# Second-layer expert weights: earlier loads into freed attention buffers, and a new order of weight splitting and routing on ScalarE and TensorE

A Trainium2 kernel in raw Bass, reviewed for correctness before it was run.

## The reference

~~~python
import numpy as np
import jax
import jax.numpy as jnp
def _softmax(x, axis=-1):
    return jax.nn.softmax(x, axis=axis)
def _gelu(x):
    return jax.nn.gelu(x, approximate=True)
def _silu(x):
    return jax.nn.silu(x)
def _sigmoid(x):
    return jax.nn.sigmoid(x)
def _layernorm(x, axis=-1, eps=1e-05):
    m = jnp.mean(x, axis=axis, keepdims=True)
    v = jnp.var(x, axis=axis, keepdims=True)
    return (x - m) / jnp.sqrt(v + eps)
def _scatter_add(tgt, idx, src, axis=0):
    return tgt.at[idx].add(src)
def _segment_sum(src, seg, n):
    return jax.ops.segment_sum(src, seg, n)
kernel_name = 'mk_xattn_ffn_d2_seqx_r4_05dbab'
def setup_inputs(seed: int=0):
    np.random.seed(seed)
    _w = jnp.asarray
    def _rec_inputs():
        import jax
        import jax.numpy as jnp
        _rk = jax.random.key(seed)
        x = 7.22e-05 + 1 * jax.random.normal(jax.random.fold_in(_rk, 1), (4, 512, 256), jnp.float32)
        _lenS = 512 - jax.random.randint(jax.random.fold_in(_rk, 7), (4,), 0, max(1, 512 // 4) + 1, jnp.int32)
        _lenS2 = 1024 - jax.random.randint(jax.random.fold_in(_rk, 8), (4,), 0, max(1, 1024 // 4) + 1, jnp.int32)
        _ctx_1024P = jax.random.normal(jax.random.fold_in(_rk, 11), (4, 16, 256), jnp.float32)
        _ctx_1024c = jax.random.dirichlet(jax.random.fold_in(_rk, 511), 0.3 * jnp.ones((16,), jnp.float32), (4, 1024))
        _ctx_1024t = jnp.einsum('bsk,bkd->bsd', _ctx_1024c, _ctx_1024P)
        _ctx_1024t = _ctx_1024t * jax.lax.rsqrt(jnp.mean(jnp.square(_ctx_1024t)) + 1e-12) * 0.953939
        ctx_1024 = -0.000514642 + 1.00011 * (_ctx_1024t + 0.3 * jax.random.normal(jax.random.fold_in(_rk, 611), (4, 1024, 256), jnp.float32))
        _validS = jnp.arange(512)[None, :] < _lenS[:, None]
        _validS2 = jnp.arange(1024)[None, :] < _lenS2[:, None]
        _causal = jnp.tril(jnp.ones((512, 512), dtype=bool))
        mask_BxSxS2_bf1 = jnp.ones((4, 512, 1024), dtype=bool)
        return (x, ctx_1024, mask_BxSxS2_bf1)
    x, ctx_1024, mask_BxSxS2_bf1 = _rec_inputs()
    def _L0_xattn_setup():
        import jax, jax.numpy as jnp
        import numpy as np
        B, L_ENC, L_DEC, D = (16, 128, 128, 256)
        key = jax.random.key(seed)
        k1, k2, k3, k4, k5, k6 = jax.random.split(key, 6)
        encoder_hc = jax.random.normal(k1, (B, L_ENC, D), dtype=jnp.float32)
        decoder_hq = jax.random.normal(k2, (B, L_DEC, D), dtype=jnp.float32)
        w_sim = jax.random.normal(k3, (3 * D,), dtype=jnp.float32) * 0.02
        b_sim = jax.random.normal(k4, (1,), dtype=jnp.float32) * 0.02
        W_qv = jax.random.normal(k5, (4 * D, D), dtype=jnp.float32) * 0.02
        b_qv = jax.random.normal(k6, (D,), dtype=jnp.float32) * 0.02
        return {'encoder_hc': encoder_hc, 'decoder_hq': decoder_hq, 'w_sim': w_sim, 'b_sim': b_sim, 'W_qv': W_qv, 'b_qv': b_qv}
    _L0_xattn_all = _L0_xattn_setup()
    _L0_xattn_in = {k: v for k, v in _L0_xattn_all.items() if k in ('w_sim', 'b_sim', 'W_qv', 'b_qv')}
    del _L0_xattn_all
    def _L0_ffn_setup():
        import jax, jax.numpy as jnp
        import numpy as np
        B, S, D = (2, 512, 256)
        DFF = 512
        E_FFN = 8
        E_ZERO = 4
        E_TOT = E_FFN + E_ZERO
        TOP_K = 2
        key = jax.random.key(seed)
        k1, k2, k3, k4 = jax.random.split(key, 4)
        x = jax.random.normal(k1, (B, S, D), dtype=jnp.float32)
        gate_w = jax.random.normal(k2, (E_TOT, D), dtype=jnp.float32) * (1.0 / np.sqrt(D))
        expert_bias = jnp.zeros((E_TOT,), dtype=jnp.float32)
        w1 = jax.random.normal(k3, (E_FFN, DFF, D), dtype=jnp.float32) * (1.0 / np.sqrt(D))
        w2 = jax.random.normal(k4, (E_FFN, D, DFF), dtype=jnp.float32) * (1.0 / np.sqrt(DFF))
        return {'x': x, 'gate_w': gate_w, 'expert_bias': expert_bias, 'w1': w1, 'w2': w2}
    _L0_ffn_all = _L0_ffn_setup()
    _L0_ffn_in = {k: v for k, v in _L0_ffn_all.items() if k in ('gate_w', 'expert_bias', 'w1', 'w2')}
    del _L0_ffn_all
    def _L1_xattn_setup():
        import jax, jax.numpy as jnp
        import numpy as np
        DIM = 256
        HEAD_DIM = 64
        NUM_HEADS = DIM // HEAD_DIM
        SCALE = HEAD_DIM ** (-0.5)
        key = jax.random.key(seed)
        k_x, k_ctx, k_wq, k_wkv, k_wo = jax.random.split(key, 5)
        B, N, M = (2, 512, 512)
        x = jax.random.normal(k_x, (B, N, DIM), dtype=jnp.float32)
        context = jax.random.normal(k_ctx, (B, M, DIM), dtype=jnp.float32)
        mask = jnp.ones((B, N, M), dtype=bool)
        s = DIM ** (-0.5)
        Wq = jax.random.normal(k_wq, (DIM, DIM), dtype=jnp.float32) * s
        Wkv = jax.random.normal(k_wkv, (DIM, 2 * DIM), dtype=jnp.float32) * s
        Wo = jax.random.normal(k_wo, (DIM, DIM), dtype=jnp.float32) * s
        return {'x': x, 'context': context, 'mask': mask, 'Wq': Wq, 'Wkv': Wkv, 'Wo': Wo}
    _L1_xattn_all = _L1_xattn_setup()
    _L1_xattn_in = {k: v for k, v in _L1_xattn_all.items() if k in ('Wq', 'Wkv', 'Wo')}
    del _L1_xattn_all
    def _L1_ffn_setup():
        import jax, jax.numpy as jnp
        import numpy as np
        TOP_K = 2
        LN_EPS = 1e-05
        B, S, H, E, F = (2, 512, 256, 8, 1024)
        def _layernorm(x, w, b):
            mu = jnp.mean(x, axis=-1, keepdims=True)
            var = jnp.mean(jnp.square(x - mu), axis=-1, keepdims=True)
            return (x - mu) * jax.lax.rsqrt(var + LN_EPS) * w + b
        key = jax.random.key(seed)
        ks = jax.random.split(key, 6)
        x = jax.random.normal(ks[0], (B, S, H), dtype=jnp.float32)
        Wg = jax.random.normal(ks[1], (H, E), dtype=jnp.float32) * 0.02
        alpha = jax.random.normal(ks[2], (E,), dtype=jnp.float32)
        ln_w = jnp.ones((E, H), dtype=jnp.float32)
        ln_b = jnp.zeros((E, H), dtype=jnp.float32)
        fc1_w = jax.random.normal(ks[3], (E, H, F), dtype=jnp.float32) * 0.02
        fc1_b = jnp.zeros((E, F), dtype=jnp.float32)
        fc2_w = jax.random.normal(ks[4], (E, F, H), dtype=jnp.float32) * 0.02
        fc2_b = jnp.zeros((E, H), dtype=jnp.float32)
        return {'x': x, 'Wg': Wg, 'alpha': alpha, 'ln_w': ln_w, 'ln_b': ln_b, 'fc1_w': fc1_w, 'fc1_b': fc1_b, 'fc2_w': fc2_w, 'fc2_b': fc2_b}
    _L1_ffn_all = _L1_ffn_setup()
    _L1_ffn_in = {k: v for k, v in _L1_ffn_all.items() if k in ('Wg', 'alpha', 'ln_w', 'ln_b', 'fc1_w', 'fc1_b', 'fc2_w', 'fc2_b')}
    del _L1_ffn_all
    return {'x': x, 'ctx_1024': ctx_1024, 'mask_BxSxS2_bf1': mask_BxSxS2_bf1, 'L0_xattn_w_sim': _L0_xattn_in['w_sim'], 'L0_xattn_b_sim': _L0_xattn_in['b_sim'], 'L0_xattn_W_qv': _L0_xattn_in['W_qv'], 'L0_xattn_b_qv': _L0_xattn_in['b_qv'], 'L0_ffn_gate_w': _L0_ffn_in['gate_w'], 'L0_ffn_expert_bias': _L0_ffn_in['expert_bias'], 'L0_ffn_w1': _L0_ffn_in['w1'], 'L0_ffn_w2': _L0_ffn_in['w2'], 'L1_xattn_Wq': _L1_xattn_in['Wq'], 'L1_xattn_Wkv': _L1_xattn_in['Wkv'], 'L1_xattn_Wo': _L1_xattn_in['Wo'], 'L1_ffn_Wg': _L1_ffn_in['Wg'], 'L1_ffn_alpha': _L1_ffn_in['alpha'], 'L1_ffn_ln_w': _L1_ffn_in['ln_w'], 'L1_ffn_ln_b': _L1_ffn_in['ln_b'], 'L1_ffn_fc1_w': _L1_ffn_in['fc1_w'], 'L1_ffn_fc1_b': _L1_ffn_in['fc1_b'], 'L1_ffn_fc2_w': _L1_ffn_in['fc2_w'], 'L1_ffn_fc2_b': _L1_ffn_in['fc2_b']}
def reference(x, ctx_1024, mask_BxSxS2_bf1, L0_xattn_w_sim, L0_xattn_b_sim, L0_xattn_W_qv, L0_xattn_b_qv, L0_ffn_gate_w, L0_ffn_expert_bias, L0_ffn_w1, L0_ffn_w2, L1_xattn_Wq, L1_xattn_Wkv, L1_xattn_Wo, L1_ffn_Wg, L1_ffn_alpha, L1_ffn_ln_w, L1_ffn_ln_b, L1_ffn_fc1_w, L1_ffn_fc1_b, L1_ffn_fc2_w, L1_ffn_fc2_b):
    import jax
    import jax.numpy as jnp
    def _L0_xattn_ref(encoder_hc, decoder_hq, w_sim, b_sim, W_qv, b_qv):
        import jax, jax.numpy as jnp
        import numpy as np
        B, L_ENC, L_DEC, D = (16, 128, 128, 256)
        d = encoder_hc.shape[-1]
        w1, w2, w3 = (w_sim[:d], w_sim[d:2 * d], w_sim[2 * d:])
        Sim = (encoder_hc @ w1)[:, :, None] + (decoder_hq @ w2)[:, None, :] + jnp.einsum('bid,bjd->bij', encoder_hc * w3, decoder_hq) + b_sim[0]
        A = jax.nn.softmax(Sim, axis=2)
        hq_hat = jnp.einsum('bij,bjd->bid', A, decoder_hq)
        Batt = jax.nn.softmax(jnp.max(Sim, axis=2), axis=1)
        hc_bar = jnp.einsum('bi,bid->bd', Batt, encoder_hc)[:, None, :]
        hc_hat = jnp.broadcast_to(hc_bar, encoder_hc.shape)
        feats = jnp.concatenate([encoder_hc, hq_hat, encoder_hc * hq_hat, encoder_hc * hc_hat], axis=-1)
        hcq = feats @ W_qv + b_qv
        return hcq
    def _L0_ffn_ref(x, gate_w, expert_bias, w1, w2):
        import jax, jax.numpy as jnp
        import numpy as np
        B, S, D = (2, 512, 256)
        DFF = 512
        E_FFN = 8
        E_ZERO = 4
        E_TOT = E_FFN + E_ZERO
        TOP_K = 2
        logits = jnp.einsum('btd,ed->bte', x, gate_w) + expert_bias
        topk_logits, topk_idx = jax.lax.top_k(logits, TOP_K)
        topk_w = jax.nn.softmax(topk_logits, axis=-1)
        onehot = jax.nn.one_hot(topk_idx, E_TOT, dtype=x.dtype)
        w = jnp.einsum('btk,btke->bte', topk_w, onehot)
        w_ffn = w[..., :E_FFN]
        w_zero = jnp.sum(w[..., E_FFN:], axis=-1)
        h = jax.nn.silu(jnp.einsum('btd,efd->btef', x, w1))
        y = jnp.einsum('btef,edf->bted', h, w2)
        out = jnp.einsum('bte,bted->btd', w_ffn, y) + w_zero[..., None] * x
        return out
    def _L1_xattn_ref(x, context, mask, Wq, Wkv, Wo):
        import jax, jax.numpy as jnp
        import numpy as np
        DIM = 256
        HEAD_DIM = 64
        NUM_HEADS = DIM // HEAD_DIM
        SCALE = HEAD_DIM ** (-0.5)
        B, N, C = x.shape
        M = context.shape[1]
        H, D = (NUM_HEADS, HEAD_DIM)
        q = (x @ Wq).reshape(B, N, H, D).transpose(0, 2, 1, 3)
        kv = (context @ Wkv).reshape(B, M, 2, H, D).transpose(2, 0, 3, 1, 4)
        k, v = (kv[0], kv[1])
        attn = jnp.einsum('bhnd,bhmd->bhnm', q, k) * SCALE
        attn = jnp.where(mask[:, None, :, :], attn, -jnp.inf)
        attn = jax.nn.softmax(attn, axis=-1)
        out = jnp.einsum('bhnm,bhmd->bhnd', attn, v)
        out = out.transpose(0, 2, 1, 3).reshape(B, N, C)
        return out @ Wo
    def _L1_ffn_ref(x, Wg, alpha, ln_w, ln_b, fc1_w, fc1_b, fc2_w, fc2_b):
        import jax, jax.numpy as jnp
        import numpy as np
        TOP_K = 2
        LN_EPS = 1e-05
        B, S, H, E, F = (2, 512, 256, 8, 1024)
        def _layernorm(x, w, b):
            mu = jnp.mean(x, axis=-1, keepdims=True)
            var = jnp.mean(jnp.square(x - mu), axis=-1, keepdims=True)
            return (x - mu) * jax.lax.rsqrt(var + LN_EPS) * w + b
        b, s, h = x.shape
        xf = x.reshape(-1, h)
        logits = xf @ Wg
        top_vals, top_idx = jax.lax.top_k(logits, TOP_K)
        gate_score = jax.nn.softmax(top_vals, axis=-1)
        one_hot = jax.nn.one_hot(top_idx, Wg.shape[1], dtype=xf.dtype)
        comb = jnp.einsum('tke,tk->te', one_hot, gate_score) * alpha
        out = jnp.zeros_like(xf)
        for e in range(Wg.shape[1]):
            hdn = _layernorm(xf, ln_w[e], ln_b[e])
            a = jax.nn.gelu(hdn @ fc1_w[e] + fc1_b[e], approximate=True)
            y = a @ fc2_w[e] + fc2_b[e]
            out = out + y * comb[:, e:e + 1]
        return out.reshape(b, s, h)
    x = x + _L0_xattn_ref(_layernorm(x, axis=-1), ctx_1024, L0_xattn_w_sim, L0_xattn_b_sim, L0_xattn_W_qv, L0_xattn_b_qv)
    x = x + _L0_ffn_ref(_layernorm(x, axis=-1), L0_ffn_gate_w, L0_ffn_expert_bias, L0_ffn_w1, L0_ffn_w2)
    x = x + _L1_xattn_ref(_layernorm(x, axis=-1), ctx_1024, mask_BxSxS2_bf1, L1_xattn_Wq, L1_xattn_Wkv, L1_xattn_Wo)
    x = x + _L1_ffn_ref(_layernorm(x, axis=-1), L1_ffn_Wg, L1_ffn_alpha, L1_ffn_ln_w, L1_ffn_ln_b, L1_ffn_fc1_w, L1_ffn_fc1_b, L1_ffn_fc2_w, L1_ffn_fc2_b)
    return x
_drawn_inputs = setup_inputs
def setup_inputs(seed=0):
    import zlib
    import numpy as np
    out = dict(_drawn_inputs(seed))
    spreads = {'L0_ffn_expert_bias': (0.0, 0.1),
     'L1_ffn_ln_w': (1.0, 0.6),
     'L1_ffn_ln_b': (0.0, 0.8),
     'L1_ffn_fc1_b': (0.0, 0.584),
     'L1_ffn_fc2_b': (0.0, 0.1)}
    factors = {}
    for name, (base, spread) in spreads.items():
        noise = np.random.default_rng([zlib.crc32(name.encode()), seed]).standard_normal(out[name].shape)
        drawn = base * np.exp(spread * noise) if base else spread * noise
        out[name] = jnp.asarray(drawn.astype(out[name].dtype))
    for name, factor in factors.items():
        out[name] = (out[name] * factor).astype(out[name].dtype)
    return out
~~~

## The kernel before

This version passed the check below.

Parts that the change does not touch are left out, as marked.

~~~python
from collections import namedtuple
from contextlib import ExitStack
import numpy as np
import concourse.bass as bass
from concourse import mybir
F32 = mybir.dt.float32
BF16 = mybir.dt.bfloat16
F32R = mybir.dt.float32r
I32 = mybir.dt.int32
U8 = mybir.dt.uint8
ALU = mybir.AluOpType
ACT = mybir.ActivationFunctionType
AX = mybir.AxisListType
ds = bass.ds
P = 128
B, S, D = 4, 512, 256
M = 1024
T = B * S // P
TB = S // P
KD = D // P
JC = M // P
H, HD = 4, 64
SCALE = float(HD) ** -0.5
E = 8
NB = (2 * T * P - E) // P + E
NBX = NB + 1
EPS = 1e-5
BIG = 3e38
LANES = 3
EARLY_LOW = (2, 3)
LATER_LOW = (0, 1)
FREE_FIRST = 4
LAST_LOW = (5, 6, 7)
ROUTED = {n: k + 1 for k, n in enumerate("load exp_in expert blk val slot g gate_at".split())}
ACT_ROUTED = {n: k + 1 for k, n in enumerate("exp_ready val0_ready off_ready lane_act".split())}
HIGH_ORDER = (0, 1, 4, 5, 6, 7)
GATHERS = 6
PARTS = 7
C_IDENT = 0
C_EPS = C_IDENT + P
C_TOKEN = C_EPS + 1
C_THR = C_TOKEN + 1
C_EXP = C_THR + T
C_PAD = C_EXP + 12 * T
C_ONES = C_PAD + 2 * NBX
C_BEFORE = C_ONES + P
C_ROW = C_BEFORE + P
C_BLK = C_ROW + P
C_TILE = C_BLK + NBX
C_END = C_TILE + 2 * T
N16 = C_END - C_ONES
ROWS = 4096
def shape_constants():
    c = np.zeros((P, C_END), np.float32)
# ... lines 55 to 98 left out
def attention0(nc, m, dram):
    with ExitStack() as ctx:
        sem = lambda n: nc.alloc_semaphore(name="a_" + n)
        sb = lambda n, s, d=F32: ctx.enter_context(nc.sbuf_tensor("a_" + n, s, d))
        ps = lambda n, s: ctx.enter_context(nc.psum_tensor("a_" + n, s, F32))
# ... lines 104 to 107 left out
        raw = [sb(f"raw{q}", [P, KD * M]) for q in range(2)]
        prob = [sb(f"prob{q}", [P, M]) for q in range(2)]
        pt_hi, pt_lo = (sb(f"pt_{p}", [P, JC, S], F32R) for p in ("hi", "lo"))
        u_t = sb("u_t", [P, KD, S])
# ... lines 112 to 139 left out
        LAST = TB - 1
        FIRST = slice(0, TB)
        REST = slice(TB, T)
        BUT_LAST = slice(0, T - TB)
        names = ("bn_done head_in x_in0 x_in1 wsim_in const_in w_in raw_in00 raw_in01 raw_in10 raw_in11 stat sqrt_done "
                 "raw_hi raw_lo enc_ready enc_tp u_ready u_ready_a u_hi u_lo qk_done max_done exp_done inv_done "
                 "prob_ready tp_lo tp_hi pt_hi pt_lo av_done hq_a hq_d enc_t_ready own_ready mtot_ready mrow_ready "
                 "mrow_tp ngmax1_ready ngmax_bc ngmax_ready bexp_ready hc_done binv_ready hc_ready wenc_ready "
                 "prod_ready bias_added proj_done x_ready zero_ready ybuf_zero c16_ready").split()
# ... lines 149 to 155 left out
        with nc.Block() as block:
# ... lines 157 to 419 left out
            def _(dve):
# ... lines 421 to 450 left out
                def invert(b, t):
                    g = b * TB + t
                    dve.wait_ge(s["exp_done"], g + 1)
                    nc.vector.reciprocal(rinv[:, g:g + 1], rsum[:, g:g + 1]).then_inc(s["inv_done"], 1)
                def low_parts(g):
                    tile = g % TB
                    for half in range(2):
# ... lines 458 to 501 left out
                norm_enc(1)
                low_parts(0)
                invert(0, 2)
                maximum(0, 3)
                make_u(1)
                dve.wait_ge(s["raw_lo"], KD + 1)
                split_low(1, cn_hi[0], cn_lo[0], 1)
                low_parts(1)
                invert(0, 3)
                u_low(1)
                dve.wait_ge(s["raw_lo"], 2 * KD + 1)
                split_low(2, ct_hi[1], ct_lo[1], 1)
                low_parts(2)
                norm_enc(2)
                dve.wait_ge(s["w_in"], 64)
                own_scores(0, range(TB))
                row_maximum(0)
                for b in range(1, B + 1):
                    p, now, more = b - 1, b < B, b < B - 1
                    if now:
                        maximum(b, 0)
                    low_parts(p * TB + 3)
                    if now:
                        invert(b, 0)
# ... lines 526 to 532 left out
                    if now:
                        low_parts(b * TB)
                    dve.wait_ge(s["ngmax_bc"], p + 1)
                    nc.vector.tensor_copy(ngmax[:], ex[:, 136:137]).then_inc(s["ngmax_ready"], 1)
# ... lines 537 to 539 left out
                    if now:
                        maximum(b, 2)
                        low_parts(b * TB + 1)
                        invert(b, 2)
                    dve.wait_ge(s["hc_done"], p + 1)
# ... lines 545 to 555 left out
                    nc.vector.tensor_copy(hq_t[:, 1, :], av[:, S:2 * S]).then_inc(s["hq_d"], 1)
                    if not now:
                        dve.wait_ge(s["bn_done"], T + B - 1)
                        variance(nc, m, dve, s["stat"], BUT_LAST, 14)
# ... lines 560 to 562 left out
                    if now:
                        maximum(b, 3)
                        row_maximum(b)
                        low_parts(b * TB + 2)
                        invert(b, 3)
                    if b + 2 < B:
# ... lines 569 to 571 left out
            def _(pool):
# ... lines 573 to 579 left out
                def normal(b, t):
                    g = b * TB + t
                    pool.wait_ge(s["inv_done"], g + 1)
                    apart(m, pool)
                    nc.gpsimd.tensor_scalar(prob[t % 2][:], prob[t % 2][:], rinv[:, g:g + 1], 1.0,
                                            ALU.mult, ALU.mult).then_inc(s["prob_ready"], 1)
                def add_bias(b):
# ... lines 587 to 611 left out
                    pool.wait_ge(s["hq_a"], p + 1)
                    pool.wait_ge(s["hq_d"], p + 1)
                    nc.gpsimd.tensor_tensor(prod_t[:], enc_t[p % 3][:], hq_t[:], ALU.mult).then_inc(s["prod_ready"], 1)
                    if now:
                        normal(b, 3)
                        add_bias(b)
def attention1(nc, m, dram, e):
    with ExitStack() as ctx:
        sem = lambda n: nc.alloc_semaphore(name=n)
        sb = lambda n, s, d=F32: ctx.enter_context(nc.sbuf_tensor("c_" + n, s, d))
        ps = lambda n, s: ctx.enter_context(nc.psum_tensor("c_" + n, s, F32))
        xn = m.rows
        xn_hi, xn_lo = (sb(f"xn_{p}", [P, KD, S], F32R) for p in ("hi", "lo"))
        ctx_t = m.stage
        ctx_hi, ctx_lo = (a[:, 0:4, :].rearrange("p (k h) j -> p k (h j)", k=KD) for a in (m.split_hi, m.split_lo))
        wkv_hi, wkv_lo = (a[:, 4:6, :] for a in (m.split_hi, m.split_lo))
        wq_hi, wq_lo = (a[:, 6, :].rearrange("p (k d) -> p k d", k=KD) for a in (m.split_hi, m.split_lo))
        y_late = [[sb(f"y{b}_{k}", [P, TB, D]) for k in range(2)] for b in (2, 3)]
        sb("gap", [P, 5248])
        q_hi, q_lo = (sb(f"q_{p}", [P, KD, S], F32R) for p in ("hi", "lo"))
        k_hi, k_lo = (sb(f"k_{p}", [P, KD, M], F32R) for p in ("hi", "lo"))
        v = sb("v", [P, JC, H, HD])
        prob = [sb(f"prob{q}", [P, M]) for q in range(4)]
        pt = [sb(f"pt{q}", [P, JC, S]) for q in range(2)]
        att_t = sb("att_t", [P, KD, S])
        att_odd = sb("att_odd", [P, 2 * P])
        wo = sb("wo", [P, KD, D])
        nmax = sb("nmax", [P, 4])
        rsum = sb("rsum", [P, 4])
        rinv = sb("rinv", [P, 4])
        minf = sb("minf", [P, TB, M], BF16)
        mask = sb("mask", [P, TB, M], U8)
        tiles = lambda a: a.rearrange("p (t d) -> p t d", d=D)
        att_rows = att_t[:].rearrange("p k s -> p (k s)")
        y_of = [(xn[:], tiles(ctx_t[:])), (tiles(prob[2][:]), tiles(prob[3][:])),
                *[[tile[:] for tile in pair] for pair in y_late]]
        scaled = (tiles(att_rows), xn[:])
        cols = lambda b, more=1: slice(b * TB, (b + more) * TB)
        sc = [ps(f"sc{q}", [P, M]) for q in range(2)]
        tp = [ps(f"tp{q}", [P, S]) for q in range(2)]
        xb = ps("xb", [P, S])
        av = ps("av", [P, S])
        ident = m.const[:, C_IDENT:C_IDENT + P]
        names = ("wo_in y0_in0 y0_in1 y1_in y2_in y3_in x_sum sum_p sum_d1 sum_d2 sum_d3 x_bn stat sqrt_done ctx_in0 ctx_in1 ctx_in2 ctx_in3 mask_in mfin_ready minf_ready ctx_hi ctx_lo xn_ready xn_tp "
                 "xn_hi xn_lo q_done q_hi q_lo k_done k_hi k_lo v_done v_in qk_done max_done exp_done inv_done prob_ready "
                 "tp_lo tp_hi pt_act pt_dve av_done att_ready proj_done x_ready").split()
        s = {n: sem("c_" + n) for n in names}
        UP = 2 * TB
        PIECES = 2 * KD
        LOW_AFTER = ((1, 2), (2, 2), (2, 3), (3, 2))
        HIGH_AFTER = ((1, 1), (1, 7), (2, 1), (2, 7))
        def three(a_hi, a_lo, b_hi, b_lo):
            return (a_hi, b_hi), (a_hi, b_lo), (a_lo, b_hi)
        def unit(b, u, side):
            return (b * UP + u) * 2 + side
        def ctx_piece(p):
            half, k = divmod(p, KD)
# ... lines 669 to 671 left out
        def heads_out(b, hp, pair):
            if b % 2 and hp == 0 and pair == 0:
                return att_odd[:]
            return att_t[:, hp, pair * 2 * P:(pair + 1) * 2 * P]
# ... lines 676 to 691 left out
        def sync(sp):
# ... lines 693 to 721 left out
            for b in range(1, B):
                for p in range(PIECES):
                    if b > 1 or p >= 2:
                        sp.wait_ge(s["ctx_lo"], PIECES * b + p - 1)
                    load_ctx(b, p)
                    if p == 1:
                        sp.wait_ge(s["mfin_ready"], TB * b)
                        load_mask(sp, b)
                        if b == 1:
                            sp.dma_start(m.b1[:], dram["b1"]).then_inc(m.bias_in, 16)
                            sp.dma_start(m.ln_w[:], dram["ln_w"]).then_inc(m.bias_in, 16)
                            sp.dma_start(m.ln_b[:], dram["ln_b"]).then_inc(m.bias_in, 16)
                if b > 1:
                    out_rows(b - 2)
                else:
                    sp.wait_ge(s["sum_p"], 2 * TB * (B - 1))
                    for n in EARLY_LOW:
                        m.load_w2(sp, n)
            sp.wait_ge(s["v_done"], B * 4)
            for n in LATER_LOW:
                m.load_w2(sp, n)
            out_rows(B - 2)
            sp.dma_start(dram["out"][T * P:(T + 1) * P, :], m.x[:, 0, :]).then_inc(m.out_ready, 16)
            sp.wait_ge(s["max_done"], B * UP * 2)
            m.load_w2(sp, FREE_FIRST)
            m.early_rows(sp)
            sp.wait_ge(s["av_done"], B * 4)
            for n in LAST_LOW:
                m.load_w2(sp, n)
            out_rows(B - 1)
        def gpsimd(pool):
            pool.sem_inc(s["ctx_lo"], PIECES)
            def ctx_low(b, p):
                k, hs = ctx_piece(p)
                pool.wait_ge(s["ctx_hi"], b * PIECES + p + 1)
                nc.gpsimd.tensor_tensor(ctx_lo[:, k, hs], ctx_raw(b, p), ctx_hi[:, k, hs], ALU.subtract).then_inc(s["ctx_lo"], 1)
            def normal(b, u):
                for side in range(2):
                    n, w = unit(b, u, side), (2 * u + side) % 4
                    pool.wait_ge(s["inv_done"], n + 1)
                    apart(m, pool)
                    nc.gpsimd.tensor_scalar(prob[w][:], prob[w][:], rinv[:, w:w + 1], 1.0,
                                            ALU.mult, ALU.mult).then_inc(s["prob_ready"], 1)
            def add_experts(b, k):
                part = (b - 1) * 2 + k
                pool.wait_ge(s[f"y{b}_in"], 32)
# ... lines 768 to 782 left out
            for b in range(B):
                for u in range(UP):
                    normal(b, u)
                    if b == 0 and u < 2:
                        add_experts(2, u)
                    if b == 0 and 1 <= u <= 2:
                        add_experts(3, u - 1)
                    if b < B - 1:
# ... lines 791 to 795 left out
        def tensor(pe):
# ... lines 797 to 810 left out
            def q_proj(c, bank, ahead=False):
                cs = slice(c * P, (c + 1) * P)
                for k in range(KD):
# ... lines 814 to 816 left out
                    for n, (lhs, rhs) in enumerate(pairs):
                        mm = nc.tensor.matmul(bank, lhs, rhs, start=(k == 0 and n == 0), stop=(k == KD - 1 and n == 2))
                mm.then_inc(s["q_done"], 1)
            def v_proj(c, bank):
# ... lines 821 to 826 left out
            def scores(b, u):
# ... lines 828 to 834 left out
                for half in range(2):
                    hs = slice(half * 512, (half + 1) * 512)
                    for n, (qx, kx) in enumerate(three(q_hi, q_lo, k_hi, k_lo)):
                        if b == 0 and u == 0 and n == 2:
                            pe.wait_ge(s["q_lo"], 1)
                        for side in range(2):
# ... lines 841 to 844 left out
            def turn(b, u, side):
                n = unit(b, u, side)
                pe.wait_ge(s["prob_ready"], n + 1)
                for half, (done, kept) in enumerate((("tp_lo", "pt_act"), ("tp_hi", "pt_dve"))):
                    if n:
                        pe.wait_ge(s[kept], n)
                    for j in range(JC // 2):
                        at = half * 512 + j * P
                        mm = nc.tensor.transpose(tp[half][:, j * P:(j + 1) * P], prob[(2 * u + side) % 4][:, at:at + P], ident)
                    mm.then_inc(s[done], 1)
            def values(b, m, part):
                hp, pair = divmod(m, 2)
                n = unit(b, 2 * m + 1, 1) + 1
                pe.wait_ge(s["pt_dve" if part else "pt_act"], n)
                if part == 0 and b * 4 + m >= 2:
                    pe.wait_ge(s["att_ready"], b * 4 + m - 1)
                for j in range(part * JC // 2, (part + 1) * JC // 2):
# ... lines 862 to 890 left out
            for b in range(B):
                before, more = b > 0, b < B - 1
                if not before:
                    pe.wait_ge(s["k_lo"], 4)
                    pe.wait_ge(s["v_in"], 2)
# ... lines 896 to 984 left out
            pe.wait_ge(s["att_ready"], B * 4)
            pe.wait_ge(s["pt_dve"], B * UP * 2)
            project(B - 1, 1, tp[1])
        def scalar(act):
# ... lines 989 to 1121 left out
        def vector(dve):
# ... lines 1123 to 1147 left out
            def maximum(b, u, side):
                t, w = u % TB, (2 * u + side) % 4
                if side == 0:
                    dve.wait_ge(s["qk_done"], b * UP + u + 1)
                    dve.wait_ge(s["minf_ready"], b * TB + t + 1)
                apart(m, dve)
# ... lines 1154 to 1160 left out
            def keep_second(b, u, side):
                t = u % TB
                dve.wait_ge(s["tp_hi"], unit(b, u, side) + 1)
                nc.vector.tensor_copy(pt[side][:, 4:8, t * P:(t + 1) * P], tp[1][:].rearrange("p (j i) -> p j i", i=P)
                                      ).then_inc(s["pt_dve"], 1)
# ... lines 1166 to 1209 left out
            for b in range(B):
# ... lines 1211 to 1230 left out
                keep_second(b, 1, 1)
                if not before:
                    summed(2)
                if (b, 2) in LOW_AFTER:
# ... lines 1235 to 1259 left out
                keep_second(b, 4, 1)
                if not more:
                    new_stats(b - 1)
                both_maxima(b, 6)
# ... lines 1264 to 1273 left out
                keep_second(b, 6, 1)
                if before and more:
                    new_stats(b - 1)
            dve.wait_ge(s["x_bn"], 2 * B - 1)
# ... lines 1278 to 1285 left out
            half_stats(0)
            m.later_low(dve, LATER_LOW[0])
            add_projection(B - 1, 1, tp[1])
            half_stats(1)
        m.x_bn = s["x_bn"]
        return Programs(sync, tensor, scalar, vector, gpsimd, s)
def experts(nc, m, dram, layer):
    first = layer == 0
    ne = 12 if first else E
    F = 512 if first else 1024
    FC = F // P
    FH = FC // 2
    HC = FH * P
    WL = LANES if first else 2
    PAIRS = T // 2
    TPX = 3
    TURNED = 0
    ACT_TILES = 4 if first else 0
    XN_OUT = 32 if first else 48
    LAST = slice(T - TB, T)
    DVE_LOW, PE_LOW, DVE_LAST = ((0, 1, 2, 3), (4, 5), (6, 7)) if first else ((LATER_LOW[1], 4), (6, 7), (5,))
    HIGH_AT = (1, 3, 5, 7) if first else (2, 5)
    LANES_ACT = 8 if first else 0
    CH = FC // 2
    STEPS = 6
    tag = "b_" if first else "d_"
    with ExitStack() as ctx:
        sem = lambda n: nc.alloc_semaphore(name=tag + n)
        sb = lambda n, s, d=F32: ctx.enter_context(nc.sbuf_tensor(tag + n, s, d))
        ident = m.const[:, C_IDENT:C_IDENT + P]
        c16 = lambda at, n: m.c16[:, at - C_ONES:at - C_ONES + n]
        if not first:
            xw = sb("xw", [P, T * D])
        w2 = sb("w2", [P, E, FC, 2, D], F32R)
        if first:
            w1 = [sb(f"w1_{q}", [P, KD, F])[:] for q in range(WL)]
            xn_all = sb("xn_all", [P, T, D])[:]
            raw = sb("raw", [P, PARTS, 512])
        else:
            xn_all = xw[:].rearrange("p (t d) -> p t d", d=D)
            w1 = [xw[:, q * KD * F:(q + 1) * KD * F].rearrange("p (k f) -> p k f", f=F) for q in range(WL)]
            b1, ln_w, ln_b = m.b1, m.ln_w, m.ln_b
            b2 = sb("b2", [P, E, D])
        gate_slot = sb("gate_slot", [P, NBX])
# ... lines 1330 to 1336 left out
        sr = lambda n, s, d=F32: scratch.enter_context(nc.sbuf_tensor(tag + n, s, d))
# ... lines 1338 to 1370 left out
        gw = sr("gw", [P, KD, ne])
        off = xt[:, 0:LANES_ACT * P // 2].bitcast(BF16).rearrange("p (n j) -> p n j", j=P)
        rowf = sr("rowf", [P, NBX])
        tile_i = sr("tile_i", [P, NBX], I32)
# ... lines 1375 to 1377 left out
        bsumf = sr("bsumf", [1, NBX])
        if not first:
            alpha = sr("alpha", [P, E])
        scratch.close()
# ... lines 1382 to 1392 left out
        pr = lambda n, s: turns.enter_context(nc.psum_tensor(tag + n, s, F32))
        tpx = [pr(f"tpx{q}", [P, 512]) for q in range(TPX)]
        lps, rank, slots = (pr(n, [P, 512]) for n in ("lps", "rank", "slots"))
        low = [pr(f"low{q}", [P, 2, D]) for q in range(2)]
        turns.close()
        ps = lambda n, s: ctx.enter_context(nc.psum_tensor(tag + n, s, F32))
# ... lines 1399 to 1413 left out
        def split_part(n, j, turn):
            if isinstance(n, int):
                return n - 31 if n >= NB - NB % STEPS and n - 31 < PARTS else None
            return turn(0, STEPS) - 1 if j == 1 else None
        def flat_part(tile, part):
            return tile[:, ds(part, 1), :].rearrange("p a j -> p (a j)")
        def load_w2(sp, e):
            sp.dma_start(w2[:, e, :, 1, :].bitcast(F32),
                         dram[f"w2_{layer}"][e].rearrange("(c p) d -> p c d", p=P)).then_inc(w2_in[e], 16)
# ... lines 1423 to 1446 left out
        def early_rows(sp):
# ... lines 1448 to 1452 left out
            sp.dma_start(dram["rows"][T * P:(T + LANES) * P, :].rearrange("(t p) d -> p t d", p=P),
                         xn_all[:, 0:LANES, :]).then_inc(s["xn_out"], 16)
        if not first:
            m.load_w2, m.high, m.early_high, m.early_low, m.later_low = load_w2, high, early_high, early_low, later_low
            m.early_normal, m.early_rows = early_normal, early_rows
        def run(eng, step):
# ... lines 1459 to 1466 left out
        def sync(sp):
# ... lines 1468 to 1474 left out
            if first:
                for e in range(E):
                    load_w2(sp, e)
                sp.wait_ge(s["xn_act"], ACT_TILES)
                sp.wait_ge(s["xn_dve"], T - ACT_TILES)
# ... lines 1480 to 1482 left out
            else:
                sp.wait_ge(s["xn_dve"], T)
                sp.dma_start(dram["rows"][(T - TB) * P:T * P, :].rearrange("(t p) d -> p t d", p=P),
                             xn_all[:, LAST, :]).then_inc(s["xn_out"], 16)
            if not first:
                sp.dma_start(b2[:], dram["b2"].partition_broadcast(P)).then_inc(s["b2_in"], 16)
            sp.wait_ge(s["routed"], ROUTED["expert"])
            if not first:
                sp.wait_ge(s["xn_out"], XN_OUT)
                sp.wait_ge(s["xn_tp"], PAIRS)
            for n in range(WL):
                load_w1(n)
            if not first:
                sp.wait_ge(s["routed"], ROUTED["g"])
                sp.dma_start(dram["gates"].rearrange("(p k t) a -> p k (t a)", p=P, k=2), g[:]).then_inc(s["g_out"], 16)
            for n in range(WL, NB):
                sp.wait_ge(s["up_done"], 4 + 2 * (n - WL) + 2)
                load_w1(n)
                if first and n == NB - TB - 6:
                    m.first_mask(sp)
                if first and n == WL + 1:
                    sp.dma_start(raw[:, 0:4, :].rearrange("p (k h) j -> p k (h j)", k=KD),
                                 dram["ctx_t"][:, 0:M].rearrange("(k p) j -> p k j", p=P)).then_inc(s["raw_in"], 16)
                    sp.dma_start(raw[:, 4:6, :], dram["Wkv"].rearrange("(k p) d -> p k d", p=P)).then_inc(s["raw_in"], 16)
                    sp.dma_start(raw[:, 6, :].rearrange("p (k d) -> p k d", k=KD),
                                 dram["Wq"].rearrange("(k p) d -> p k d", p=P)).then_inc(s["raw_in"], 16)
            if not first:
                sp.wait_ge(m.out_ready, 16 * (B + 1))
                for q in range(LANES):
                    sp.wait_ge(scattered[q], 16 * (NB // LANES))
        def gpsimd(pool):
# ... lines 1514 to 1544 left out
            for n in range(GATHERS):
                gather(n)
            if not first:
                pool.wait_ge(s["routed"], ROUTED["gate_at"])
                pool.wait_ge(s["g_out"], 16)
                for n in range(LANES):
                    take_gate(n)
            for n in range(NB):
                if n + GATHERS < NB:
                    gather(n + GATHERS)
                scatter(n)
                if first and NB - TB - 3 <= n < NB - 3:
                    m.first_mask_tile(pool, n - (NB - TB - 3))
                if not first and n + LANES < NB:
                    take_gate(n + LANES)
        def scalar(act):
            act.sem_inc(s["hid_ready"], 4)
            act.sem_inc(s["w2_lo_act"], 2)
            def low_out(e):
                for c in range(CH):
                    act.wait_ge(s["w2_low_ps"], (e - PE_LOW[0]) * CH + c + 1)
                    nc.scalar.activation(w2[:, e, 2 * c:2 * c + 2, 1, :], low[c % 2][:], ACT.Copy).then_inc(s["w2_lo_act"], 1)
            for t in range(ACT_TILES):
                nc.scalar.activation(xn_all[:, t, :], m.x[:, t, :], ACT.Identity, scale=m.rstd[:, t:t + 1],
                                     bias=m.nmr[:, t:t + 1]).then_inc(s["xn_act"], 1)
            for i in range(PAIRS):
                act.wait_ge(s["xn_tp"], i + 1)
                if i >= TPX:
                    act.wait_ge(s["logit_done"], i - TPX + 1)
                nc.scalar.activation(xn_t[i % TPX].rearrange("p a k t -> p (a k t)"), tpx[i % TPX][:],
                                     ACT.Copy).then_inc(s["xn_t"], 1)
                if i == 2:
                    act.wait_ge(s["stat"], 7 if first else 6)
                    nc.scalar.activation(m.std[:, LAST], m.var[:, LAST], ACT.Sqrt,
                                         bias=m.const[:, C_EPS:C_EPS + 1]).then_inc(s["sqrt_done"], 1)
                if i in HIGH_AT:
                    high(act, (0, 1, 2, 3)[HIGH_AT.index(i)] if first else HIGH_AT.index(i) + 4)
            for e in PE_LOW:
                high(act, e)
            act.wait_ge(s["routed"], ROUTED["exp_in"])
            nc.scalar.activation(e2[:], dlog[:], ACT.Exp).then_inc(s["act_routed"], 1)
            def value_parts():
                act.wait_ge(s["routed"], ROUTED["blk"])
                nc.scalar.activation(val[:, :, 0, :], in_blk[:], ACT.Copy, scale=m.const[:, C_TOKEN:C_TOKEN + 1]
                                     ).then_inc(s["act_routed"], 1)
                if not LANES_ACT:
                    return
                tail = slice(2 * T - LANES_ACT, 2 * T)
                for n in range(2 * T - LANES_ACT, 2 * T):
                    op = nc.scalar.activation(off[:, n - tail.start, :], c16(C_ROW, P), ACT.Abs, scale=-1.0,
                                              bias=lane[:].rearrange("p k t -> p (k t)")[:, n:n + 1])
                op.then_inc(s["act_routed"], 1)
                act.wait_ge(s["act_routed"], ACT_ROUTED["off_ready"])
                nc.scalar.activation(in_lane[:, tail, :], off, ACT.Relu, scale=-1.0,
                                     bias=m.const[:, C_ONES:C_ONES + 1]).then_inc(s["act_routed"], 1)
            for e in PE_LOW:
                low_out(e)
                if e == PE_LOW[1 if first else 0]:
                    value_parts()
            if first:
                for e in DVE_LAST:
                    high(act, e)
            nc.scalar.activation(m.spare1[:], m.const[:, C_EPS:C_EPS + 1], ACT.Silu if first else ACT.Gelu_apprx_tanh)
            if not first:
                act.wait_ge(m.bias_in, 48)
                act.wait_ge(m.out_ready, 16 * (B + 1))
                act.wait_ge(s["routed"], ROUTED["expert"])
            def step(n, j, turn):
                q = j % 2
                if not first:
                    e = act.value_load(expert_of[0:1, ds(n, 1)], min_val=0, max_val=E - 1)
                for h in range(2):
                    cs = slice(h * FH, (h + 1) * FH)
                    act.wait_ge(s["up_done"], n * 2 + h + 5)
                    act.wait_ge(s["hid_t_ready"], n * 2 + h + 1)
                    src = hps[q][h][:, 0:HC].rearrange("p (c t) -> p c t", t=P)
                    if first:
                        op = nc.scalar.activation(hid[q][:, cs, :], src, ACT.Silu)
                    else:
                        for c in range(FH):
# ... lines 1625 to 1631 left out
                if first:
                    part = split_part(n, j, turn)
                    if part is not None:
                        act.wait_ge(s["raw_in"], 48)
                        nc.scalar.activation(flat_part(m.split_hi, part), flat_part(raw, part), ACT.Copy).then_inc(s["split_hi"], 1)
# ... lines 1637 to 1639 left out
        def tensor(pe):
            def warm(n, bank):
                for _ in range(n):
                    nc.tensor.matmul(bank[:, 0:N16], c16(C_ONES, P), m.c16[:], start=True, stop=True)
            def turn_pair(i):
                if 2 * i < ACT_TILES:
                    pe.wait_ge(s["xn_act"], 2 * i + 2)
# ... lines 1647 to 1655 left out
            def logits(i):
                pe.wait_ge(s["xn_t"], i + 1)
                for a in range(2):
                    t = 2 * i + a
                    for k in range(KD):
                        mm = nc.tensor.matmul(lps[:, t * ne:(t + 1) * ne], xn_t[i % TPX][:, a, k, :], gw[:, k, :],
                                              start=(k == 0), stop=(k == KD - 1))
                mm.then_inc(s["logit_done"], 1)
            def low_parts(n):
                e = pe.value_load(m.ids[0:1, n:n + 1], min_val=0, max_val=E - 1)
                pe.wait_ge(s["w2_hi"], high_count(n))
                for c in range(CH):
                    pe.wait_ge(s["w2_lo_act"], (n - PE_LOW[0]) * CH + c + 1)
                    nc.tensor.matmul(low[c % 2][:].rearrange("p a d -> p (a d)"), ident,
                                     w2[:, ds(e, 1), 2 * c:2 * c + 2, 1, :].bitcast(F32), start=True, stop=False)
                    nc.tensor.matmul(low[c % 2][:].rearrange("p a d -> p (a d)"), m.nident[:],
                                     w2[:, ds(e, 1), 2 * c:2 * c + 2, 0, :], start=False, stop=True).then_inc(s["w2_low_ps"], 1)
            AHEAD = 2
            if first:
                warm(5, rank)
            for i in range(AHEAD):
                turn_pair(i)
            pe.wait_ge(s["w_in"], 32)
            for i in range(PAIRS):
                if i + AHEAD < (PAIRS if first else PAIRS - AHEAD):
                    turn_pair(i + AHEAD)
                if not first and i == PAIRS - AHEAD:
                    for late in range(i, PAIRS):
                        turn_pair(late)
                logits(i)
                warm(1, rank)
            pe.wait_ge(s["routed"], ROUTED["load"])
            nc.tensor.matmul(rank[:, 0:E * T], c16(C_ONES, P), load[:], start=True, stop=True)
            nc.tensor.matmul(rank[:, E * T:2 * E * T], c16(C_BEFORE, P), load[:],
                             start=True, stop=True).then_inc(s["pe_routed"], 1)
            for e in PE_LOW:
                low_parts(e)
            pe.wait_ge(s["routed"], ROUTED["val"])
            pe.wait_ge(s["act_routed"], ACT_ROUTED["val0_ready"])
            for n in range(2 * T):
                if n == 2 * T - LANES_ACT:
                    pe.wait_ge(s["act_routed"], ACT_ROUTED["lane_act"])
                elif n % 8 == 0:
                    pe.wait_ge(s["lane_ready"], n // 8 + 1)
                mm = nc.tensor.matmul(slots[:, 0:2 * NBX], in_lane[:, n, :], val[:, n, :, :].rearrange("p a b -> p (a b)"),
                                      start=(n == 0), stop=(n == 2 * T - 1))
            mm.then_inc(s["pe_routed"], 1)
            warm(8, rank)
            def turn_in(n, j, turn):
                pe.wait_ge(gathered[j % GATHERS], turn(j, GATHERS) * 16 + 16)
                pe.wait_ge(s["xg_t_ready"], n + 1)
                for k in range(KD):
                    mm = nc.tensor.transpose(tin[j % 2][:, k * P:(k + 1) * P], xg[j % GATHERS][:, k * P:(k + 1) * P], ident)
                mm.then_inc(s["xg_tp"], 1)
            def up(n, j, turn):
                pe.wait_ge(s["xg_t_ready"], n + 3)
                pe.wait_ge(w1_in[j % WL], turn(j, WL) * 16 + 16)
                for h in range(2):
                    pe.wait_ge(s["hid_ready"], n * 2 + h + 1)
                    for c in range(FH):
                        at = (h * FH + c) * P
                        for k in range(KD):
                            mm = nc.tensor.matmul(hps[j % 2][h][:, c * P:(c + 1) * P], w1[j % WL][:, k, at:at + P],
                                                  xg_t[j % 2][:, k, :], start=(k == 0), stop=(k == KD - 1))
                    mm.then_inc(s["up_done"], 1)
            def down(n, j, e):
                pe.wait_ge(s["y_ready"], n + 1)
                out = yps[j % 2]
                for c in range(FC):
# ... lines 1725 to 1744 left out
            def step(n, j, turn):
                last = isinstance(n, int)
                e = pe.value_load(expert_of[0:1, ds(n, 1)], min_val=0, max_val=E - 1)
                if not last or n + 1 < NB:
                    up(n + 1, j + 1, turn)
                if not last or n + 2 < NB:
                    turn_in(n + 2, j + 2, turn)
                if last and n == 0:
                    pe.wait_ge(s["w2_lo"], len(DVE_LOW + DVE_LAST) + (0 if first else 2 * len(EARLY_LOW) + 1))
                    pe.wait_ge(s["w2_lo_act"], len(PE_LOW) * CH + 2)
                down(n, j, e)
            run(pe, step)
        def vector(dve):
            V = nc.vector
# ... lines 1759 to 1791 left out
            expert_no = m.const[:, C_EXP:C_EXP + ne * T]
            dve.wait_ge(s["logit_done"], PAIRS)
            lgt = lps[:, 0:T * ne].rearrange("p (t e) -> p e t", e=ne)
            if first:
# ... lines 1796 to 1813 left out
            dve.wait_ge(s["pe_routed"], TURNED + 1)
            tot, lower = rank[:, 0:E * T], rank[:, E * T:2 * E * T]
            beside(V.tensor_tensor_scan(cum[:, 1:1 + E * T], ones, tot, 0.0, ALU.mult, ALU.add))
            after(V.tensor_reduce(count[:], tot.rearrange("p (e t) -> p e t", t=T), AX.X, ALU.add))
# ... lines 1818 to 1842 left out
            V.tensor_tensor(val[:, :, 1, :], in_blk[:], by_b(c16(C_TILE, 2 * T)), ALU.mult).then_inc(s["routed"], 1)
            for n in range(2 * T - LANES_ACT):
                op = V.tensor_scalar(in_lane[:, n, :], c16(C_ROW, P), lane[:].rearrange("p k t -> p (k t)")[:, n:n + 1], None, ALU.is_equal)
                if n % 8 == 7:
# ... lines 1847 to 1945 left out
def build(nc, dram):
    m = Mem()
    with ExitStack() as top:
        m.sem = lambda name: top.enter_context(nc.semaphore(name))
        sb = lambda n, s, d=F32: top.enter_context(nc.sbuf_tensor(n, s, d))
# ... lines 1951 to 1967 left out
        with nc.cleanup_on_exit():
            last = experts(nc, m, dram, 1)
            with ExitStack() as kept:
                kb = lambda n, s, d=F32: kept.enter_context(nc.sbuf_tensor("k_" + n, s, d))
# ... lines 1972 to 2003 left out
def kernel(x, ctx_1024, mask_BxSxS2_bf1, L0_xattn_w_sim, L0_xattn_b_sim, L0_xattn_W_qv, L0_xattn_b_qv,
# ... lines 2005 to 2038 left out
    dram = {n: nc.dram_tensor(f"in_{n}", a.shape, mybir.dt.from_np(a.dtype), kind="ExternalInput").ap()
            for n, a in host.items()}
    dram["rows"] = nc.dram_tensor("rows", [(T + LANES) * P, D], F32, kind="Internal").ap()
    dram["ybuf"] = nc.dram_tensor("ybuf", [2 * ROWS, D], F32, kind="Internal").ap()
    dram["gates"] = nc.dram_tensor("gates", [P * 2 * T, 1], F32, kind="Internal").ap()
    dram["out"] = nc.dram_tensor("out_x", [(T + 1) * P, D], F32, kind="ExternalOutput").ap()
# ... lines 2045 to 2048 left out
~~~

## The change

The change shortens the gap between the second attention and the second expert layer. `prob` is placed ahead of `v`, so that the slot of expert 5's weights falls on buffers that die before the last value products, and its load can start with expert 4's. The second layer also hands eight of the `in_lane` tiles to ScalarE. The two PE-made low parts are spread out: one goes before the routing matmuls and one after the slot matmuls, where the PE would otherwise idle. The last two transposes simply follow the normal two-ahead order.

~~~diff
--- before.py
+++ after.py
@@ -28,10 +28,10 @@
 BIG = 3e38
 LANES = 3
 EARLY_LOW = (2, 3)
 LATER_LOW = (0, 1)
-FREE_FIRST = 4
-LAST_LOW = (5, 6, 7)
+FREE_FIRST = (4, 5)
+LAST_LOW = (6, 7)
 ROUTED = {n: k + 1 for k, n in enumerate("load exp_in expert blk val slot g gate_at".split())}
 ACT_ROUTED = {n: k + 1 for k, n in enumerate("exp_ready val0_ready off_ready lane_act".split())}
 HIGH_ORDER = (0, 1, 4, 5, 6, 7)
 GATHERS = 6
@@ -629,10 +629,10 @@
         y_late = [[sb(f"y{b}_{k}", [P, TB, D]) for k in range(2)] for b in (2, 3)]
         sb("gap", [P, 5248])
         q_hi, q_lo = (sb(f"q_{p}", [P, KD, S], F32R) for p in ("hi", "lo"))
         k_hi, k_lo = (sb(f"k_{p}", [P, KD, M], F32R) for p in ("hi", "lo"))
+        prob = [sb(f"prob{q}", [P, M]) for q in range(4)]
         v = sb("v", [P, JC, H, HD])
-        prob = [sb(f"prob{q}", [P, M]) for q in range(4)]
         pt = [sb(f"pt{q}", [P, JC, S]) for q in range(2)]
         att_t = sb("att_t", [P, KD, S])
         att_odd = sb("att_odd", [P, 2 * P])
         wo = sb("wo", [P, KD, D])
@@ -742,9 +742,11 @@
                 m.load_w2(sp, n)
             out_rows(B - 2)
             sp.dma_start(dram["out"][T * P:(T + 1) * P, :], m.x[:, 0, :]).then_inc(m.out_ready, 16)
             sp.wait_ge(s["max_done"], B * UP * 2)
-            m.load_w2(sp, FREE_FIRST)
+            sp.wait_ge(s["tp_hi"], B * UP * 2 - 2)
+            for n in FREE_FIRST:
+                m.load_w2(sp, n)
             m.early_rows(sp)
             sp.wait_ge(s["av_done"], B * 4)
             for n in LAST_LOW:
                 m.load_w2(sp, n)
@@ -1303,10 +1305,10 @@
     ACT_TILES = 4 if first else 0
     XN_OUT = 32 if first else 48
     LAST = slice(T - TB, T)
     DVE_LOW, PE_LOW, DVE_LAST = ((0, 1, 2, 3), (4, 5), (6, 7)) if first else ((LATER_LOW[1], 4), (6, 7), (5,))
-    HIGH_AT = (1, 3, 5, 7) if first else (2, 5)
-    LANES_ACT = 8 if first else 0
+    HIGH_AT = (1, 3, 5, 7) if first else (2, 4)
+    LANES_ACT = 8
     CH = FC // 2
     STEPS = 6
     tag = "b_" if first else "d_"
     with ExitStack() as ctx:
@@ -1580,8 +1582,10 @@
                 if i in HIGH_AT:
                     high(act, (0, 1, 2, 3)[HIGH_AT.index(i)] if first else HIGH_AT.index(i) + 4)
             for e in PE_LOW:
                 high(act, e)
+            if not first:
+                low_out(PE_LOW[0])
             act.wait_ge(s["routed"], ROUTED["exp_in"])
             nc.scalar.activation(e2[:], dlog[:], ACT.Exp).then_inc(s["act_routed"], 1)
             def value_parts():
                 act.wait_ge(s["routed"], ROUTED["blk"])
@@ -1596,12 +1600,15 @@
                 op.then_inc(s["act_routed"], 1)
                 act.wait_ge(s["act_routed"], ACT_ROUTED["off_ready"])
                 nc.scalar.activation(in_lane[:, tail, :], off, ACT.Relu, scale=-1.0,
                                      bias=m.const[:, C_ONES:C_ONES + 1]).then_inc(s["act_routed"], 1)
-            for e in PE_LOW:
-                low_out(e)
-                if e == PE_LOW[1 if first else 0]:
-                    value_parts()
+            if first:
+                for e in PE_LOW:
+                    low_out(e)
+                value_parts()
+            else:
+                value_parts()
+                low_out(PE_LOW[1])
             if first:
                 for e in DVE_LAST:
                     high(act, e)
             nc.scalar.activation(m.spare1[:], m.const[:, C_EPS:C_EPS + 1], ACT.Silu if first else ACT.Gelu_apprx_tanh)
@@ -1676,21 +1683,21 @@
             for i in range(AHEAD):
                 turn_pair(i)
             pe.wait_ge(s["w_in"], 32)
             for i in range(PAIRS):
-                if i + AHEAD < (PAIRS if first else PAIRS - AHEAD):
+                if i + AHEAD < PAIRS:
                     turn_pair(i + AHEAD)
-                if not first and i == PAIRS - AHEAD:
-                    for late in range(i, PAIRS):
-                        turn_pair(late)
                 logits(i)
                 warm(1, rank)
+            if not first:
+                low_parts(PE_LOW[0])
             pe.wait_ge(s["routed"], ROUTED["load"])
             nc.tensor.matmul(rank[:, 0:E * T], c16(C_ONES, P), load[:], start=True, stop=True)
             nc.tensor.matmul(rank[:, E * T:2 * E * T], c16(C_BEFORE, P), load[:],
                              start=True, stop=True).then_inc(s["pe_routed"], 1)
-            for e in PE_LOW:
-                low_parts(e)
+            if first:
+                for e in PE_LOW:
+                    low_parts(e)
             pe.wait_ge(s["routed"], ROUTED["val"])
             pe.wait_ge(s["act_routed"], ACT_ROUTED["val0_ready"])
             for n in range(2 * T):
                 if n == 2 * T - LANES_ACT:
@@ -1699,9 +1706,11 @@
                     pe.wait_ge(s["lane_ready"], n // 8 + 1)
                 mm = nc.tensor.matmul(slots[:, 0:2 * NBX], in_lane[:, n, :], val[:, n, :, :].rearrange("p a b -> p (a b)"),
                                       start=(n == 0), stop=(n == 2 * T - 1))
             mm.then_inc(s["pe_routed"], 1)
-            warm(8, rank)
+            if not first:
+                low_parts(PE_LOW[1])
+            warm(8 if first else 4, rank)
             def turn_in(n, j, turn):
                 pe.wait_ge(gathered[j % GATHERS], turn(j, GATHERS) * 16 + 16)
                 pe.wait_ge(s["xg_t_ready"], n + 1)
                 for k in range(KD):
~~~

## The check

The check is the build for the chip, then a run in the instruction-level simulator with its race detector on. The run must end, and the outputs must be finite and agree with the reference within bounds. The ways it can end:

A. it passes
B. a data race: two accesses to the same memory (SBUF, PSUM or DRAM) that nothing orders, a PSUM bank conflict among them
C. a semaphore race: a wait that different increments can meet, or an increment or clear that is not ordered with a wait and can change what the wait sees
D. deadlock or hang: instructions wait on each other for ever, whether the build finds the cycle, the simulator stops, or the run times out
E. NaN or inf turns up in an output or on the way
F. wrong values: finite, but they differ from the reference by more than the check allows
G. a read of memory that was never written or still holds another tile's data, or an access out of bounds
H. the build refuses the kernel: no space, an operand or instruction that the hardware rules do not allow, or a check of the builder such as low-precision accumulation
I. the chip stops the program with an error

## The review, before the run

**Early load of `w2[5]` over attention buffers (highest risk).** In float columns, `w2` takes 4096 per expert. After the gap the attention now holds q (2 x 1024), k (2 x 2048), then `prob[0]` and `prob[1]` (2 x 1024), which is 8192, exactly two experts. So `prob[2]` starts beyond `w2[5]` by the same margin by which `q_hi` starts beyond `w2[3]`. The passing version already needed that margin to be non-negative, because experts 2 and 3 load while q is live. Experts 4 and 5 therefore touch only the gap tail, q, k and `prob[0..1]`.

- q and k: `sp.wait_ge(s["max_done"], B * UP * 2)` follows every score matmul.
- `prob[0]`, `prob[1]`: the index is `(2 * u + side) % 4`, so their last use is b=3, u=6, units 60 and 61. `tp_hi` is then 62, which is `B * UP * 2 - 2`. `turn` does the low half first and increments `tp_hi` on the last transpose. The exp write and the Pool normalisation come earlier through `prob_ready`.
- `prob[2..3]`, `v` and `pt[0]` lie under experts 6 and 7, still behind `av_done`.

**New addresses of `prob` and `v` against the first expert layer.** `v` now lies on the end of that layer's `xn_all` and the first 128 columns of `raw`. `v` is written only after a PE projection. The raw splits must precede that projection, because it reads their results. The row stores of `xn_all` precede the gathers that the PE waited for. A late reader of `xn_all` in the omitted code is the one thing not visible. `y1` moves to other `xn_all` columns and must follow the completed scatters.

**Transposes.** `turn_pair(6)` now comes before `logits(4)`. It needs tiles 12 and 13, hence ScalarE's Sqrt at i=2. From the PE that needs only `xn_tp` of 3, which the PE reaches at i=0. The `tpx` bank reuse needs `xn_t` of i at PE step i, and `logits(i-1)` has already waited for that. There is no cycle. `high(act, 5)` at i=4 needs a load that depends on nothing later.

**Low parts.** ScalarE does high 6, high 7, `low_out(6)`, exp, `value_parts`, `low_out(7)`. The PE does logits, `low_parts(6)`, rank, slots, `low_parts(7)`. Every wait points backwards:
- `low_parts(6)` needs high 6.
- Rank needs DVE "load".
- Slots need `val0_ready` and `lane_act`, neither of which waits for `low_parts(7)`.

`w2_lo_act` starts at 2. Expert 7 chunk 0 waits for 5, which means chunk 2 of expert 6 has left `low[0]`. The final value is 10, matching `len(PE_LOW) * CH + 2`.

The `low` banks may alias main-loop banks. The last two `low_out(7)` reads were already after `value_parts` before, with the same later wait for 10 before `down`, so no edge is lost. The attention readers of the banks under `low` precede the last normalised tiles, which the PE has consumed.

**`LANES_ACT = 8` in layer 1.**
- DVE makes 24 tiles and signals `lane_ready` three times. The PE waits for 1, 2, 3, then `lane_act` at n=24.
- `act_routed` runs 1 to 4 with one incrementer.
- `off` takes 512 columns of `xt`, free once all logits are done, which "blk" implies.
- `lane` must exist before "blk". The first layer relies on the same thing.
- `relu(1 - |lane - row|)` equals the equality test for integers.

**Build and numerics.** Sizes are unchanged and no new operand form appears. `warm` only drops to four and writes a bank already consumed. The arithmetic of the weights is the same.

**Least trusted:** the moved `v` and `prob` over first-layer buffers, since part of that code is not shown. Next is `off` in layer 1's `xt`.

A 86%, B 6%, C 1%, D 3%, E 0.5%, F 2%, G 0.5%, H 1%, I 0%

Forecast: A

## The result

The version passed the check. It also gave the right result on a Trainium2 chip.

## Which parts matter

Each of these was run through the same check:

- the change without its part at lines 633 to 746 (from `v = sb("v", [P, JC, H, HD])`) of the kernel before: was refused by the build ("ValueError: Slice must be None, int, slice, DynSlice, or RuntimeValue /   line 1986, in build: @block.sync /   line 1989, in _: second.sync(sp)")
- the change without its part at lines 1307 to 1308 (from `HIGH_AT = (1, 3, 5, 7) if first else (2, 5)`) of the kernel before: passed the check

## Why

**The early load of `w2[5]`.** One expert takes FC x 2 x D = 8 x 2 x 256 = 4096 float columns of `w2`. After the gap the attention now holds q (2048), k (4096), `prob[0]` and `prob[1]` (1024 each), in all 8192, which is two experts. The passing version already loaded experts 2 and 3 while q was live, so `q_hi` starts at or beyond the end of `w2[3]`. By the same distance, `prob[2]` starts at or beyond the end of `w2[5]`. The two early loads therefore reach only the gap, q, k and the first two `prob` buffers.

Two waits cover those. `sp.wait_ge(s["max_done"], B * UP * 2)` follows every score matmul, so q and k are dead. `sp.wait_ge(s["tp_hi"], B * UP * 2 - 2)` asks for 62. `prob` is indexed `(2 * u + side) % 4`, so buffers 0 and 1 are last read at b = 3, u = 6, as units 60 and 61. Units 62 and 63 use buffers 2 and 3, which may still be live.

`turn` transposes the low half first and increments `tp_hi` on the last transpose of the high half. Hence 62 means both halves of unit 61 are read.

Two slips would break this; neither was run. A wait of 60 would let the load overwrite `prob[0]` and `prob[1]` under the PE. With `v` still ahead of `prob`, `w2[5]` would lie on `v`, which the value products read until `av_done`.

**`prob` and `v` at new addresses.** Together they fill the same 6144 columns, so `pt` and everything after it stay in place. Against the first expert layer, `v` moves onto the end of `xn_all` and the first columns of `raw`. The race detector reported nothing there, although some of the ordering code is left out above.

**Low parts on the PE and ScalarE.** The PE now runs logits, `low_parts(6)`, the rank matmuls, the slot matmuls, then `low_parts(7)`. ScalarE runs `high` for 6 and 7, `low_out(6)`, the exponential, `value_parts`, then `low_out(7)`. Each wait of one on the other is for something the other engine places before its own matching wait. The slot matmuls need `val0_ready` and `lane_act`, and `value_parts` stands before `low_out(7)`. Putting `low_out(7)` ahead of `value_parts` with the new PE order would make a cycle: ScalarE would wait for `w2_low_ps` from matmuls placed after the slot matmuls, which wait for `value_parts` (not run).

The counts still fit. `w2_lo_act` starts at 2. Expert 7's first chunk waits for 5, reached when ScalarE has copied chunk 2 of expert 6 out of `low[0]`. The total is 2 + 8 = 10, which is `len(PE_LOW) * CH + 2`.

**Eight lane tiles on ScalarE.** With `LANES_ACT = 8` the DVE makes 24 tiles and increments `lane_ready` three times. The PE waits for 1, 2 and 3, then for `lane_act` at n = 24. For integers, relu(1 - |lane - row|) equals the equality test.

**What the runs settle.** Restoring `HIGH_AT` and `LANES_ACT` also passed, so the rest does not need that piece. Removing the layout and load part was refused at build, inside `second.sync(sp)`. The likely cause is that the old `m.load_w2(sp, FREE_FIRST)` then passes a tuple as an index. That run shows the constant and the loop belong together; it says nothing about the new wait or the new order of buffers, which no run tested separately.

## On a chip

The wait on `tp_hi` lets one increment on the last transpose stand for all earlier PE reads of `prob`, which rests on the Trainium skill's TensorE page: matmuls complete in program order. The version also gave the right result on the chip; how often that was repeated is not shown.

## The review in hindsight

The forecast was right. The deciding step was the layout sum, "8192, exactly two experts", joined to "`tp_hi` is then 62, which is `B * UP * 2 - 2`": the first says which buffers the new load covers, the second that those buffers are dead. The review avoided needing an absolute address by taking the margin from the loads of experts 2 and 3 in the passing version.

The check of PE order against ScalarE order also held, including the start value of 2 in `w2_lo_act` and the wait for 5.

One place was closed only by comparison: "The first layer relies on the same thing" stands in for an ordering of `lane` before "blk" in the second layer. The result bears it out, but the step was an analogy, not a traced wait.

## What to carry to other kernels

When a load is moved earlier over dying buffers, compute the span it covers in columns, list every buffer in that span, and find the last access to each by its rotation index; the wait value must be no lower than the count that marks that access complete. When work is reordered on two engines that feed each other, write both orders side by side and check that each wait points to something the other engine does before its own matching wait. A build refusal when part of a change is left out may only show that a name changed type, so it does not prove the omitted part necessary for ordering.
